# A change to a kernel

A Trainium2 kernel in Tile for eight cores. Each change is traced through the code before it is run; then its result is given, and at the end why.

## The inputs

From the reference program:

~~~python
kernel_name = 'mk_adaln_d1_jaxref_r8_2682d9'
_drawn_inputs = setup_float32
def setup_float32(seed: int=0):
    np.random.seed(seed)
    _w = jnp.asarray
    def _L0_attn_setup():
        import jax, jax.numpy as jnp
        import numpy as np
        DIM_IN, DIM_K, DIM_V, NH = (128, 128, 128, 16)
        DK, DV = (DIM_K // NH, DIM_V // NH)
        key = jax.random.key(0)
        kx, kq, kk, kv = jax.random.split(key, 4)
        x = jax.random.normal(kx, (4, 256, DIM_IN), dtype=jnp.float32)
        Wq = jax.random.normal(kq, (DIM_K, DIM_IN), dtype=jnp.float32) / np.sqrt(DIM_IN)
        Wk = jax.random.normal(kk, (DK, DIM_IN), dtype=jnp.float32) / np.sqrt(DIM_IN)
        Wv = jax.random.normal(kv, (DV, DIM_IN), dtype=jnp.float32) / np.sqrt(DIM_IN)
        return {'x': x, 'Wq': Wq, 'Wk': Wk, 'Wv': Wv}
    _L0_attn_in = _L0_attn_setup()
    def _L0_ffn_setup():
        import jax, jax.numpy as jnp
        import numpy as np
        TOP_K = 2
        key = jax.random.key(0)
        ks = jax.random.split(key, 6)
        B, T, H, E, F = (2, 256, 128, 8, 512)
        s = 0.02
        return {'hidden_states': jax.random.normal(ks[0], (B, T, H), dtype=jnp.float32), 'router_w': jax.random.normal(ks[1], (E, H), dtype=jnp.float32) * s, 'w1': jax.random.normal(ks[2], (E, F, H), dtype=jnp.float32) * s, 'b1': jax.random.normal(ks[3], (E, F), dtype=jnp.float32) * s, 'w2': jax.random.normal(ks[4], (E, H, F), dtype=jnp.float32) * s, 'b2': jax.random.normal(ks[5], (E, H), dtype=jnp.float32) * s}
    _L0_ffn_in = _L0_ffn_setup()
    _L0_c = _w((lambda *s: np.random.randn(*s).astype(np.float32) * 0.05)(8, 128))
    _L0_wmod = _w((lambda *s: np.random.randn(*s).astype(np.float32) * 0.05)(128, 6 * 128) * 128 ** (-0.5))
    _d = {'L0_attn_x': _L0_attn_in['x'], 'L0_attn_Wq': _L0_attn_in['Wq'], 'L0_attn_Wk': _L0_attn_in['Wk'], 'L0_attn_Wv': _L0_attn_in['Wv'], 'L0_ffn_router_w': _L0_ffn_in['router_w'], 'L0_ffn_w1': _L0_ffn_in['w1'], 'L0_ffn_b1': _L0_ffn_in['b1'], 'L0_ffn_w2': _L0_ffn_in['w2'], 'L0_ffn_b2': _L0_ffn_in['b2'], 'L0_c': _L0_c, 'L0_wmod': _L0_wmod}
    _x0 = _d['L0_attn_x']
    _d['L0_attn_x'] = jax.random.normal(jax.random.fold_in(jax.random.key(0), 1), (8, 512, 128), dtype=_x0.dtype)
    del _x0
    return _d
def setup_float32(seed=0):
    import zlib
    import numpy as np
    out = dict(_drawn_inputs(seed))
    spreads = {}
    factors = {'L0_ffn_router_w': 6.366,
     'L0_ffn_w1': 6.052,
     'L0_ffn_b1': 8.0,
     'L0_ffn_w2': 5.951,
     'L0_ffn_b2': 8.0}
    for name, (base, spread) in spreads.items():
        noise = np.random.default_rng([zlib.crc32(name.encode()), seed]).standard_normal(out[name].shape)
        drawn = base * np.exp(spread * noise) if base else spread * noise
        out[name] = jnp.asarray(drawn.astype(out[name].dtype))
    for name, factor in factors.items():
        out[name] = (out[name] * factor).astype(out[name].dtype)
    return out
def setup_inputs():
    return {k: jnp.asarray(v).astype(jnp.bfloat16) for k, v in setup_float32(0).items()}
~~~

## The kernel

This version passes the check below.

~~~python
import dataclasses
from concourse import mybir
import concourse.bass as bass
from concourse.masks import make_identity
AF = mybir.ActivationFunctionType
ALU = mybir.AluOpType
BF = mybir.dt.bfloat16
F32 = mybir.dt.float32
I32 = mybir.dt.int32
U32 = mybir.dt.uint32
SCALE = 8.0 ** -0.5
EPS = 1e-5
def input_shard_spec():
    cores = ("core_a", "core_b", "hbm")
    return {"L0_attn_x": (cores, None, None), "L0_c": (cores, None)}
def kernel(tc, ins, outs):
    nc = tc.nc
    out = outs[0]
    with (
        tc.tile_pool(name="const", bufs=1) as cp,
        tc.tile_pool(name="work", bufs=1) as wp,
        tc.tile_pool(name="pp", bufs=6) as pp,
        tc.tile_pool(name="ps_sc", bufs=3, space=bass.MemoryType.PSUM) as ps_sc,
        tc.tile_pool(name="ps_av", bufs=1, space=bass.MemoryType.PSUM) as ps_av,
        tc.tile_pool(name="ps_mm", bufs=1, space=bass.MemoryType.PSUM) as ps_mm,
    ):
        def mm_tile():
            return ps_mm.tile([128, 512], F32, name="mm")
        def av_tile():
            return ps_av.tile([128, 512], F32, name="av")
        def sc_tile():
            return ps_sc.tile([128, 1024], F32, name="sc")
        def body():
            nc.scalar.preload_act_table_set("natural_log_exp_and_others")
            xt = cp.tile([128, 4, 128], BF, name="xt")
            nc.sync.dma_start(out=xt[:], in_=ins["L0_attn_x"][0].rearrange("(p t) d -> p t d", t=4))
            c_col = cp.tile([128, 1], BF, name="c_col")
            nc.sync.dma_start(out=c_col[:], in_=ins["L0_c"][0:1, :].rearrange("o p -> p o"))
            wmod = cp.tile([128, 768], BF, name="wmod")
            nc.sync.dma_start(out=wmod[:], in_=ins["L0_wmod"][:, :])
            wkv = cp.tile([16, 128], BF, name="wkv")
            nc.sync.dma_start(out=wkv[0:8, :], in_=ins["L0_attn_Wk"][:, :])
            wq = cp.tile([128, 128], BF, name="wq")
            nc.sync.dma_start(out=wq[:], in_=ins["L0_attn_Wq"][:, :])
            nc.sync.dma_start(out=wkv[8:16, :], in_=ins["L0_attn_Wv"][:, :])
            rw = cp.tile([8, 128], BF, name="rw")
            nc.sync.dma_start(out=rw[:], in_=ins["L0_ffn_router_w"][:, :])
            b2n = cp.tile([8, 128], BF, name="b2n")
            nc.sync.dma_start(out=b2n[:], in_=ins["L0_ffn_b2"][:, :])
            w1t0 = cp.tile([128, 8, 512], BF, name="w1t0")
            w2t0 = cp.tile([128, 4, 8, 128], BF, name="w2t0")
            b1z = cp.tile([128, 8, 512], BF, name="b1z")
            ident = cp.tile([128, 128], BF, name="ident")
            make_identity(nc, ident[:])
            wqT = cp.tile([128, 152], BF, name="wqT")
            nc.gpsimd.memset(wqT[:, 128:152], 0.0)
            wkT = cp.tile([128, 128], BF, name="wkT")
            nc.gpsimd.memset(wkT[:], 0.0)
            vz = cp.tile([128, 4, 48], BF, name="vz")
            nc.gpsimd.memset(vz[:], 0.0)
            nc.gpsimd.memset(vz[:, :, 24:25], 1.0)
            epsc = cp.tile([128, 1], F32, name="epsc")
            nc.gpsimd.memset(epsc[:], EPS)
            identf = cp.tile([128, 128], F32, name="identf")
            nc.gpsimd.tensor_copy(identf[:], ident[:])
            mhalf = cp.tile([128, 2], F32, name="mhalf")
            nc.gpsimd.memset(mhalf[:], -0.5)
            iot = cp.tile([128, 8], F32, name="iot")
            nc.gpsimd.iota(iot[:], pattern=[[1, 8]], base=0, channel_multiplier=0, allow_small_or_imprecise_dtypes=True)
            pidx = cp.tile([128, 1], I32, name="pidx")
            nc.gpsimd.iota(pidx[:], pattern=[[1, 1]], base=0, channel_multiplier=1)
            econ = cp.tile([128, 128], F32, name="econ")
            nc.gpsimd.affine_select(econ[:], identf[:], pattern=[[0, 128]], compare_op=ALU.not_equal, fill=-1.0, base=-127, channel_multiplier=1)
            nc.gpsimd.memset(econ[:, 127:128], 0.0)
            onesf = cp.tile([128, 128], F32, name="onesf")
            nc.gpsimd.memset(onesf[:], 1.0)
            xn2f = [wp.tile([128, 2, 128], F32, name=f"xn2f{h}") for h in range(2)]
            wb = [wp.tile([128, 2, 128], BF, name=f"wb{h}") for h in range(2)]
            for h in range(2):
                nc.gpsimd.memset(xn2f[h][:, :, 127:128], 1.0)
                nc.gpsimd.memset(wb[h][:], 0.0)
            b2r = cp.tile([128, 128], BF, name="b2r")
            nc.gpsimd.memset(b2r[:], 0.0)
            nc.gpsimd.memset(b1z[:].rearrange("p e f -> p (e f)").bitcast(F32), 0.0)
            wg16 = cp.tile([128, 2, 128], BF, name="wg16")
            for a in range(2):
                base = wmod[:, 256 + 16 * a:256 + 16 * a + 128]
                nc.gpsimd.tensor_copy(
                    wg16[:, a, :].rearrange("p (g h d) -> p g h d", g=4, h=2),
                    dataclasses.replace(base, ap=[base.ap[0], [32, 4], [8, 2], [1, 16]]))
            w1r = ins["L0_ffn_w1"].rearrange("e f z -> (e f) z")
            w1o = w1t0[:].rearrange("p e f -> p (e f)").unsqueeze(1)
            for i in range(2):
                nc.sync.dma_start_transpose(out=w1o[:, :, 2048 * i:2048 * i + 2048], in_=w1r[2048 * i:2048 * i + 2048, :])
            w2r = ins["L0_ffn_w2"].rearrange("e h f -> (e h) f")
            w2o = w2t0[:].rearrange("p t e h -> p t (e h)")
            for i in range(2):
                nc.sync.dma_start_transpose(out=w2o[:, :, 512 * i:512 * i + 512], in_=w2r[512 * i:512 * i + 512, :])
            nc.sync.dma_start(out=b1z[127:128, :, :], in_=ins["L0_ffn_b1"].rearrange("(o e) f -> o e f", o=1))
            mv = wp.tile([128, 4, 2], F32, name="mv1")
            rs1 = wp.tile([128, 4], F32, name="rs1")
            lnv = wp.tile([128, 4], F32, name="lnv")
            def ln1_stats(a):
                for t in (2 * a, 2 * a + 1):
                    st = wp.tile([128, 6], F32, name=f"st1{t}")
                    nc.vector.bn_stats(st[:], xt[:, t, :])
                    nc.vector.bn_aggr(mv[:, t, :], st[:])
                s = slice(2 * a, 2 * a + 2)
                nc.scalar.activation(lnv[:, s], mv[:, s, 1], AF.Ln, bias=epsc[:])
                nc.scalar.activation(rs1[:, s], lnv[:, s], AF.Exp, scale=-0.5)
            ln1_stats(0)
            nc_ = wp.tile([128, 1], F32, name="nc_")
            nc.vector.tensor_scalar(nc_[:], c_col[:], -1.0, 80.0, op0=ALU.mult, op1=ALU.min)
            ec = wp.tile([128, 1], F32, name="ec")
            nc.scalar.activation(ec[:], nc_[:], AF.Exp)
            ec1 = wp.tile([128, 1], F32, name="ec1")
            nc.vector.tensor_scalar(ec1[:], ec[:], 1.0, None, op0=ALU.add)
            rc = wp.tile([128, 1], F32, name="rc")
            nc.vector.reciprocal(rc[:], ec1[:])
            sc = wp.tile([128, 1], BF, name="sc")
            nc.vector.tensor_tensor(sc[:], rc[:], c_col[:], op=ALU.mult)
            pw = av_tile()
            pwb = pw[:].bitcast(BF)
            nc.tensor.transpose(pwb[:, 128:144], wkv[:], ident[0:16, 0:16])
            nc.tensor.transpose(pwb[:, 0:128], wq[:], ident[:])
            wvT = cp.tile([128, 8], BF, name="wvT")
            nc.scalar.copy(
                wkT[:].rearrange("p (g d) -> p g d", g=4)[:, :, 0:8],
                pwb[:, 128:136].unsqueeze(1).to_broadcast([128, 4, 8]),
            )
            nc.scalar.copy(wqT[:, 0:128], pwb[:, 0:128])
            nc.scalar.copy(wvT[:], pwb[:, 136:144])
            pm = mm_tile()
            for i in range(2):
                nc.tensor.matmul(pm[:, i:i + 1], lhsT=wmod[:, 128 * i:128 * i + 128], rhs=sc[:], start=True, stop=True)
            sa = cp.tile([128, 1], F32, name="sa")
            ca1 = cp.tile([128, 1], F32, name="ca1")
            nc.vector.tensor_scalar(ca1[:], pm[:, 1:2], 1.0, None, op0=ALU.add)
            nc.vector.tensor_copy(sa[:], pm[:, 0:1])
            xn = wp.tile([128, 4, 128], BF, name="xn")
            hT = wp.tile([128, 512], BF, name="hT")
            def ln1_apply(a):
                pt = sc_tile()
                ptb = pt[:].bitcast(BF)
                for k in range(2):
                    t = 2 * a + k
                    nc.vector.tensor_scalar(xn[:, t, :], xt[:, t, :], mv[:, t, 0:1], rs1[:, t:t + 1], op0=ALU.subtract, op1=ALU.mult)
                    nc.tensor.transpose(ptb[:, 128 * k:128 * k + 128], xn[:, t, :], ident[:])
                nc.vector.tensor_scalar(hT[:, 256 * a:256 * a + 256], ptb[:, 0:256], ca1[:], sa[:], op0=ALU.mult, op1=ALU.add)
            ln1_apply(0)
            ln1_stats(1)
            kT = wp.tile([128, 512], BF, name="kT")
            qT = [wp.tile([128, 512], BF, name=f"qT{j}") for j in range(4)]
            def proj(o, w, half):
                nc.tensor.matmul(o, lhsT=w, rhs=hT[:, 256 * half:256 * half + 256], start=True, stop=True)
            def wqv(j):
                return wqT[:, 8 * j:8 * j + 128]
            p0 = mm_tile()
            proj(p0[:, 0:256], wkT[:], 0)
            proj(p0[:, 256:512], wqv(0), 0)
            nc.vector.tensor_copy(kT[:, 0:256], p0[:, 0:256])
            nc.scalar.copy(qT[0][:, 0:256], p0[:, 256:512])
            ln1_apply(1)
            pexp = {}
            def scores(u):
                half, j, ktp = u // 8, (u % 8) // 2, u % 2
                tl = [sc_tile(), sc_tile()]
                for k in range(2):
                    kt = 2 * ktp + k
                    for g in range(4):
                        gp, gi = divmod(g, 2)
                        nc.tensor.matmul(
                            tl[gp][:, 512 * gi + 256 * k:512 * gi + 256 * k + 256],
                            lhsT=kT[32 * g:32 * g + 8, 128 * kt:128 * kt + 128],
                            rhs=qT[j][32 * g:32 * g + 8, 256 * half:256 * half + 256],
                            start=True, stop=True,
                        )
                ps = []
                for gp in range(2):
                    p = pp.tile([128, 1024], BF, name="p")
                    nc.scalar.activation(p[:], tl[gp][:], AF.Exp, scale=SCALE)
                    ps.append(p)
                pexp[u] = ps
            def av(u, pav):
                j, ktp = (u % 8) // 2, u % 2
                a, hh = divmod(j, 2)
                ps = pexp.pop(u)
                for k in range(2):
                    kt = 2 * ktp + k
                    for g in range(4):
                        gp, gi = divmod(g, 2)
                        nc.tensor.matmul(
                            pav[32 * g:32 * g + 32, 256 * a:256 * a + 256],
                            lhsT=vz[:, kt, 16 - 16 * hh:48 - 16 * hh],
                            rhs=ps[gp][:, 512 * gi + 256 * k:512 * gi + 256 * k + 256],
                            start=(hh == 0 and kt == 0), stop=(hh == 1 and kt == 3),
                            skip_group_check=True,
                            tile_position=(0, 32 * g),
                        )
            gate16 = cp.tile([128, 2], F32, name="gate16")
            gbc = cp.tile([128, 1], F32, name="gbc")
            cb1 = cp.tile([128, 1], F32, name="cb1")
            sb_ = cp.tile([128, 1], F32, name="sb_")
            qb = cp.tile([128, 128], BF, name="qb")
            qf = cp.tile([128, 128], F32, name="qf")
            dgb = cp.tile([128, 128], F32, name="dgb")
            gbB = cp.tile([128, 128], F32, name="gbB")
            rwT = cp.tile([128, 8], F32, name="rwT")
            rwQ = cp.tile([128, 8], F32, name="rwQ")
            w1T = cp.tile([128, 8, 512], BF, name="w1T")
            w2T = cp.tile([128, 8, 4, 128], BF, name="w2T")
            def t_k1q1():
                p = av_tile()
                proj(p[:, 0:256], wkT[:], 1)
                proj(p[:, 256:512], wqv(1), 0)
                nc.vector.tensor_copy(kT[:, 256:512], p[:, 0:256])
                nc.vector.tensor_copy(qT[1][:, 0:256], p[:, 256:512])
            def t_vq2():
                p = mm_tile()
                for kt in range(4):
                    nc.tensor.matmul(p[:, 8 * kt:8 * kt + 8], lhsT=hT[:, 128 * kt:128 * kt + 128], rhs=wvT[:], start=True, stop=True)
                proj(p[:, 256:512], wqv(2), 0)
                nc.vector.tensor_copy(vz[:, :, 16:24], p[:, 0:32].rearrange("p (k d) -> p k d", k=4))
                nc.vector.tensor_copy(qT[2][:, 0:256], p[:, 256:512])
            def t_q3():
                p = mm_tile()
                proj(p[:, 0:256], wqv(3), 0)
                pb = p[:].bitcast(BF)
                nc.tensor.transpose(pb[:, 512:520], rw[:], ident[0:8, 0:8])
                nc.vector.tensor_copy(qT[3][:, 0:256], p[:, 0:256])
                nc.vector.tensor_copy(rwT[:], pb[:, 512:520])
            def t_mod():
                p = mm_tile()
                for a in range(2):
                    nc.tensor.matmul(p[:, a:a + 1], lhsT=wg16[:, a, :], rhs=sc[:], start=True, stop=True)
                for o, i in ((2, 5), (3, 3), (4, 4)):
                    nc.tensor.matmul(p[:, o:o + 1], lhsT=wmod[:, 128 * i:128 * i + 128], rhs=sc[:], start=True, stop=True)
                md = wp.tile([128, 5], F32, name="md")
                nc.vector.tensor_copy(md[:], p[:, 0:5])
                nc.vector.tensor_scalar(cb1[:], md[:, 4:5], 1.0, None, op0=ALU.add)
                g3 = md[:, 0:3]
                sgn = wp.tile([128, 3], F32, name="sgn")
                nc.vector.tensor_scalar(sgn[:], g3, 0.0, 2.0, op0=ALU.is_ge, op1=ALU.mult)
                ngm = wp.tile([128, 3], F32, name="ngm")
                nc.vector.tensor_scalar(ngm[:], g3, -1.0, 0.25, op0=ALU.mult, op1=ALU.max)
                mag = wp.tile([128, 3], F32, name="mag")
                nc.vector.tensor_tensor(mag[:], g3, ngm[:], op=ALU.max)
                gt = wp.tile([128, 3], F32, name="gt")
                nc.vector.scalar_tensor_tensor(gt[:], sgn[:], -1.0, mag[:], op0=ALU.add, op1=ALU.mult)
                pm8 = wp.tile([128, 1], I32, name="pm8")
                nc.vector.tensor_scalar(pm8[:], pidx[:], 8, None, op0=ALU.bitwise_and)
                msk = wp.tile([128, 1], F32, name="msk")
                nc.vector.tensor_scalar(msk[:], pm8[:], 0, None, op0=ALU.is_equal)
                gm = wp.tile([128, 2], F32, name="gm")
                nc.vector.tensor_scalar(gm[:], gt[:, 0:2], 1.0, msk[:], op0=ALU.subtract, op1=ALU.mult)
                nc.vector.tensor_scalar(gate16[:], gm[:], 1.0, None, op0=ALU.add)
                nc.vector.tensor_copy(gbc[:], gt[:, 2:3])
                nc.vector.tensor_copy(sb_[:], md[:, 3:4])
                nc.vector.tensor_scalar(qf[:], econ[:], cb1[:], None, op0=ALU.mult)
                nc.vector.tensor_copy(qf[:, 127:128], sb_[:])
                nc.vector.tensor_copy(qb[:], qf[:])
                nc.vector.tensor_scalar(dgb[:], identf[:], gbc[:], None, op0=ALU.mult)
            def t_q4(j):
                p = mm_tile()
                proj(p[:, 0:256], wqv(j), 1)
                proj(p[:, 256:512], wqv(j + 1), 1)
                nc.vector.tensor_copy(qT[j][:, 256:512], p[:, 0:256])
                nc.vector.tensor_copy(qT[j + 1][:, 256:512], p[:, 256:512])
            def t_gbrw():
                p = mm_tile()
                nc.tensor.matmul(p[:, 0:128], lhsT=onesf[:], rhs=dgb[:], start=True, stop=True)
                nc.tensor.matmul(p[:, 128:136], lhsT=qf[:], rhs=rwT[:], start=True, stop=True)
                nc.vector.tensor_copy(gbB[:], p[:, 0:128])
                nc.vector.tensor_copy(rwQ[:], p[:, 128:136])
                nc.vector.tensor_tensor(b2r[0:8, :], b2n[:], gbB[0:8, :], op=ALU.mult)
                for e in range(8):
                    nc.gpsimd.tensor_tensor(
                        w2T[:, e, :, :], w2t0[:, :, e, :],
                        gbB[:].unsqueeze(1).to_broadcast([128, 4, 128]), op=ALU.mult)
            def t_w1(e):
                p = mm_tile()
                nc.tensor.matmul(p[:], lhsT=qb[:], rhs=w1t0[:, e, :], start=True, stop=True)
                nc.vector.tensor_tensor(w1T[:, e, :], p[:], b1z[:, e, :], op=ALU.add)
            accS = [wp.tile([128, 2, 256], F32, name=f"accS{h}") for h in range(2)]
            x1 = [wp.tile([128, 2, 128], F32, name=f"x1{h}") for h in range(2)]
            xTb = [wp.tile([128, 256], BF, name=f"xTb{h}") for h in range(2)]
            xTf = [wp.tile([128, 256], F32, name=f"xTf{h}") for h in range(2)]
            acc = [wp.tile([128, 2, 128], F32, name=f"acc{h}") for h in range(2)]
            wts = [wp.tile([128, 2, 8], F32, name=f"wts{h}") for h in range(2)]
            def post_evac(h, pav, a):
                nc.vector.tensor_scalar(accS[h][:, a, :], pav[:, 256 * a:256 * a + 256], gate16[:, a:a + 1], None, op0=ALU.mult)
            def post1(h, pt):
                pv = pt.rearrange("p (t g a q) -> p t g a q", t=2, g=4, a=2)
                for t in range(2):
                    for a in range(2):
                        nc.tensor.transpose(pv[:, t, :, a, :], accS[h][:, a, 128 * t:128 * t + 128], identf[:])
                ph = pt.rearrange("p (s q) -> p s q", q=16)
                rec = wp.tile([128, 32], F32, name=f"rec{h}")
                nc.vector.reciprocal(rec[:].unsqueeze(2), ph[:, :, 8:9])
                at = wp.tile([128, 32, 8], F32, name=f"at{h}")
                nc.vector.tensor_tensor(at[:], ph[:, :, 0:8], rec[:].unsqueeze(2).to_broadcast([128, 32, 8]), op=ALU.mult)
                nc.vector.tensor_tensor(
                    x1[h][:].rearrange("p a b -> p (a b)"), at[:].rearrange("p a b -> p (a b)"),
                    xt[:, 2 * h:2 * h + 2, :].rearrange("p a b -> p (a b)"), op=ALU.add)
                mv2 = wp.tile([128, 2, 2], F32, name=f"mv2{h}")
                for t in range(2):
                    st = wp.tile([128, 6], F32, name=f"st2{h}{t}")
                    nc.vector.bn_stats(st[:], x1[h][:, t, :])
                    nc.vector.bn_aggr(mv2[:, t, :], st[:])
                ve = wp.tile([128, 2], F32, name=f"ve{h}")
                nc.vector.tensor_scalar(ve[:], mv2[:, :, 1], EPS, None, op0=ALU.add)
                rs = wp.tile([128, 2], F32, name=f"rs2{h}")
                nc.gpsimd.tensor_tensor(rs[:], ve[:], mhalf[:], op=ALU.pow)
                for t in range(2):
                    nc.vector.tensor_scalar(xn2f[h][:, t, 0:127], x1[h][:, t, 0:127], mv2[:, t, 0:1], rs[:, t:t + 1], op0=ALU.subtract, op1=ALU.mult)
            def post2(h, pt):
                for t in range(2):
                    nc.tensor.transpose(pt[:, 128 * t:128 * t + 128], xn2f[h][:, t, :], identf[:])
                nc.vector.tensor_copy(xTb[h][:], pt[:, 0:256])
                nc.vector.tensor_copy(xTf[h][:], pt[:, 0:256])
            def post3(h, pt, use_exp):
                for t in range(2):
                    nc.tensor.matmul(pt[:, 8 * t:8 * t + 8], lhsT=xTf[h][:, 128 * t:128 * t + 128], rhs=rwQ[:], start=True, stop=True)
                lg = wp.tile([128, 2, 8], F32, name=f"lg{h}")
                nc.vector.tensor_copy(lg[:].rearrange("p a b -> p (a b)"), pt[:, 0:16])
                mx = wp.tile([128, 2, 8], F32, name=f"mx{h}")
                ix = wp.tile([128, 2, 8], U32, name=f"ix{h}")
                for t in range(2):
                    nc.vector.max_with_indices(mx[:, t, :], ix[:, t, :], lg[:, t, :])
                df = wp.tile([128, 2], F32, name=f"df{h}")
                nc.vector.tensor_tensor(df[:].unsqueeze(2), mx[:, :, 1:2], mx[:, :, 0:1], op=ALU.subtract)
                ixf = wp.tile([128, 2, 8], F32, name=f"ixf{h}")
                nc.vector.tensor_copy(ixf[:].rearrange("p a b -> p (a b)"), ix[:].rearrange("p a b -> p (a b)"))
                w01 = wp.tile([128, 2, 2], F32, name=f"w01{h}")
                tw = wp.tile([128, 2], F32, name=f"tw{h}")
                if use_exp:
                    nc.scalar.activation(tw[:], df[:], AF.Exp)
                    e1 = wp.tile([128, 2], F32, name=f"e1{h}")
                    nc.vector.tensor_scalar(e1[:], tw[:], 1.0, None, op0=ALU.add)
                    nc.vector.reciprocal(w01[:, :, 0], e1[:])
                    nc.vector.tensor_tensor(w01[:, :, 1], w01[:, :, 0], tw[:], op=ALU.mult)
                else:
                    nc.scalar.activation(tw[:], df[:], AF.Tanh, scale=0.5)
                    nc.vector.tensor_scalar(w01[:, :, 0], tw[:], -0.5, 0.5, op0=ALU.mult, op1=ALU.add)
                    nc.vector.tensor_scalar(w01[:, :, 1], tw[:], 0.5, 0.5, op0=ALU.mult, op1=ALU.add)
                for t in range(2):
                    w0 = wp.tile([128, 8], F32, name=f"wa_{h}_{t}")
                    nc.vector.tensor_scalar(w0[:], iot[:], ixf[:, t, 0:1], w01[:, t, 0:1], op0=ALU.is_equal, op1=ALU.mult)
                    w1_ = wp.tile([128, 8], F32, name=f"wc_{h}_{t}")
                    nc.vector.tensor_scalar(w1_[:], iot[:], ixf[:, t, 1:2], w01[:, t, 1:2], op0=ALU.is_equal, op1=ALU.mult)
                    nc.vector.tensor_tensor(wts[h][:, t, :], w0[:], w1_[:], op=ALU.add)
                nc.vector.tensor_copy(wb[h][:, :, 0:8], wts[h][:])
            wbT = [wp.tile([128, 256], BF, name=f"wbT{h}") for h in range(2)]
            def post4(h, pt):
                ptb = pt.bitcast(BF)
                for t in range(2):
                    nc.tensor.transpose(ptb[:, 128 * t:128 * t + 128], wb[h][:, t, :], ident[:])
                nc.vector.tensor_copy(wbT[h][:], ptb[:, 0:256])
            def post5(h, pt):
                for t in range(2):
                    nc.tensor.matmul(pt[:, 128 * t:128 * t + 128], lhsT=wbT[h][:, 128 * t:128 * t + 128], rhs=b2r[:], start=True, stop=True)
                nc.vector.tensor_tensor(acc[h][:].rearrange("p a b -> p (a b)"), pt[:, 0:256], x1[h][:].rearrange("p a b -> p (a b)"), op=ALU.add)
            pavs = {}
            misc = {
                1: [t_q3],
                2: [t_mod],
                3: [lambda: t_q4(0)],
                4: [lambda: t_q4(2), lambda: post_evac(0, pavs[0], 0)],
                5: [t_gbrw, lambda: t_w1(0)],
                6: [lambda: t_w1(1)],
                7: [lambda: t_w1(2)],
                8: [lambda: post_evac(0, pavs[0], 1), lambda: t_w1(3)],
                9: [lambda: post1(0, mm_tile()[:])],
                10: [lambda: t_w1(4)],
                11: [lambda: post2(0, mm_tile()[:])],
                12: [lambda: post3(0, mm_tile()[:], True), lambda: post_evac(1, pavs[1], 0)],
                13: [lambda: t_w1(5)],
                14: [lambda: post4(0, mm_tile()[:])],
                15: [lambda: post5(0, mm_tile()[:]), lambda: t_w1(6)],
            }
            scores(0)
            t_k1q1()
            t_vq2()
            for u in range(16):
                if u + 1 < 16:
                    scores(u + 1)
                if u >= 1:
                    h = (u - 1) // 8
                    if h not in pavs:
                        pavs[h] = av_tile()[:]
                    av(u - 1, pavs[h])
                for f in misc.get(u, []):
                    f()
            nc.scalar.preload_act_table_set("gelu_and_others")
            av(15, pavs[1])
            post_evac(1, pavs[1], 1)
            outb = cp.tile([128, 4, 128], BF, name="outb")
            ges = {}
            def moe_a(h, e):
                ph = sc_tile()
                for ft in range(4):
                    nc.tensor.matmul(ph[:, 256 * ft:256 * ft + 256], lhsT=w1T[:, e, 128 * ft:128 * ft + 128], rhs=xTb[h][:], start=True, stop=True)
                g_ = pp.tile([128, 1024], BF, name="p")
                nc.scalar.activation(g_[:], ph[:], AF.Gelu)
                ges[(h, e)] = g_
            def moe_b(h, e):
                g_ = ges.pop((h, e))
                po = (mm_tile() if e % 2 == 0 else av_tile())[:]
                for t in range(2):
                    for ft in range(4):
                        nc.tensor.matmul(po[:, 128 * t:128 * t + 128], lhsT=g_[:, 256 * ft + 128 * t:256 * ft + 128 * t + 128], rhs=w2T[:, e, ft, :], start=(ft == 0), stop=(ft == 3))
                for t in range(2):
                    dst = outb[:, 2 * h + t, :] if e == 7 else acc[h][:, t, :]
                    nc.vector.scalar_tensor_tensor(dst, po[:, 128 * t:128 * t + 128], wts[h][:, t, e:e + 1], acc[h][:, t, :], op0=ALU.mult, op1=ALU.add)
            seq = [(h, e) for h in range(2) for e in range(8)]
            post_tasks = {
                0: [lambda: post1(1, sc_tile()[:, 0:512])],
                1: [lambda: t_w1(7)],
                3: [lambda: post2(1, sc_tile()[:, 0:512])],
                4: [lambda: post3(1, sc_tile()[:, 0:512], False)],
                6: [lambda: post4(1, sc_tile()[:, 0:512])],
                7: [lambda: post5(1, sc_tile()[:, 0:512])],
            }
            moe_a(*seq[0])
            for i, s in enumerate(seq):
                if i + 1 < len(seq):
                    moe_a(*seq[i + 1])
                for f in post_tasks.get(i, []):
                    f()
                moe_b(*s)
            return outb
        with tc.manual_schedule():
            outb = body()
        every = wp.tile([128, 8, 512], BF, name="every")
        with tc.collective(replica_groups=[list(range(8))], shared_outs=[every[:]], sems=1) as cc:
            (recv,) = cc.sems
            cc.remote_dma_broadcast_einops(every[:], outb[:].rearrange("p a b -> p (a b)"), remote_sem=recv, repeat="R p f -> S p R f")
            cc.wait_inc(recv, 16, acquire=[every[:]])
        nc.sync.dma_start(out=out.rearrange("r (p t) d -> p r (t d)", t=4), in_=every[:])
~~~

## The check

Each version is built for the chip and then run in the instruction-level simulator with its race detector on. The run must end, and the outputs must be finite and agree with the reference within bounds. A version can fail by a data race, a semaphore race, a deadlock, NaN or inf, wrong values, a read of memory that it has not written, or a refusal by the build. The simulator fills memory that was never written with NaN and refuses most reads of bytes that still belong to an earlier tile. Tile gives a tile its slot at its first write; tiles of one tag take their slots in the order in which the code first writes them, while other ready work may be reordered; a deadlock over slots is found when the kernel is built.

## Change 1, to the kernel above

~~~diff
--- before.py
+++ after.py
@@ -209,6 +209,7 @@
             rwQ = cp.tile([128, 8], F32, name="rwQ")
             w1T = cp.tile([128, 8, 512], BF, name="w1T")
             w2T = cp.tile([128, 8, 4, 128], BF, name="w2T")
+            hold = []
             def t_k1q1():
                 p = av_tile()
                 proj(p[:, 0:256], wkT[:], 1)
@@ -224,13 +225,14 @@
                 nc.vector.tensor_copy(qT[2][:, 0:256], p[:, 256:512])
             def t_q3():
                 p = mm_tile()
+                hold.append(p)
                 proj(p[:, 0:256], wqv(3), 0)
                 pb = p[:].bitcast(BF)
                 nc.tensor.transpose(pb[:, 512:520], rw[:], ident[0:8, 0:8])
                 nc.vector.tensor_copy(qT[3][:, 0:256], p[:, 0:256])
                 nc.vector.tensor_copy(rwT[:], pb[:, 512:520])
             def t_mod():
-                p = mm_tile()
+                p = hold.pop()[:, 384:512]
                 for a in range(2):
                     nc.tensor.matmul(p[:, a:a + 1], lhsT=wg16[:, a, :], rhs=sc[:], start=True, stop=True)
                 for o, i in ((2, 5), (3, 3), (4, 4)):
@@ -362,21 +364,21 @@
                 nc.vector.tensor_tensor(acc[h][:].rearrange("p a b -> p (a b)"), pt[:, 0:256], x1[h][:].rearrange("p a b -> p (a b)"), op=ALU.add)
             pavs = {}
             misc = {
-                1: [t_q3],
-                2: [t_mod],
-                3: [lambda: t_q4(0)],
-                4: [lambda: t_q4(2), lambda: post_evac(0, pavs[0], 0)],
-                5: [t_gbrw, lambda: t_w1(0)],
+                1: [t_q3, t_mod],
+                2: [lambda: t_q4(0)],
+                3: [lambda: t_q4(2)],
+                4: [t_gbrw],
+                5: [lambda: t_w1(0)],
                 6: [lambda: t_w1(1)],
                 7: [lambda: t_w1(2)],
-                8: [lambda: post_evac(0, pavs[0], 1), lambda: t_w1(3)],
+                8: [lambda: post_evac(0, pavs[0], 0), lambda: post_evac(0, pavs[0], 1), lambda: t_w1(3)],
                 9: [lambda: post1(0, mm_tile()[:])],
                 10: [lambda: t_w1(4)],
-                11: [lambda: post2(0, mm_tile()[:])],
-                12: [lambda: post3(0, mm_tile()[:], True), lambda: post_evac(1, pavs[1], 0)],
-                13: [lambda: t_w1(5)],
-                14: [lambda: post4(0, mm_tile()[:])],
-                15: [lambda: post5(0, mm_tile()[:]), lambda: t_w1(6)],
+                11: [lambda: t_w1(5)],
+                12: [lambda: post2(0, mm_tile()[:])],
+                13: [lambda: post3(0, mm_tile()[:], True)],
+                14: [lambda: t_w1(6)],
+                15: [lambda: post4(0, mm_tile()[:])],
             }
             scores(0)
             t_k1q1()
@@ -393,6 +395,7 @@
                     f()
             nc.scalar.preload_act_table_set("gelu_and_others")
             av(15, pavs[1])
+            post_evac(1, pavs[1], 0)
             post_evac(1, pavs[1], 1)
             outb = cp.tile([128, 4, 128], BF, name="outb")
             ges = {}
@@ -415,21 +418,23 @@
             seq = [(h, e) for h in range(2) for e in range(8)]
             post_tasks = {
                 0: [lambda: post1(1, sc_tile()[:, 0:512])],
-                1: [lambda: t_w1(7)],
                 3: [lambda: post2(1, sc_tile()[:, 0:512])],
                 4: [lambda: post3(1, sc_tile()[:, 0:512], False)],
                 6: [lambda: post4(1, sc_tile()[:, 0:512])],
                 7: [lambda: post5(1, sc_tile()[:, 0:512])],
             }
             moe_a(*seq[0])
+            t_w1(7)
+            moe_a(*seq[1])
+            post5(0, av_tile()[:])
             for i, s in enumerate(seq):
-                if i + 1 < len(seq):
+                if 2 <= i + 1 < len(seq):
                     moe_a(*seq[i + 1])
+                moe_b(*s)
                 for f in post_tasks.get(i, []):
                     f()
-                moe_b(*s)
             return outb
-        with tc.manual_schedule():
+        with tc.manual_schedule(engines={mybir.EngineType.PE, mybir.EngineType.Activation}):
             outb = body()
         every = wp.tile([128, 8, 512], BF, name="every")
         with tc.collective(replica_groups=[list(range(8))], shared_outs=[every[:]], sems=1) as cc:
~~~

### Trace

1. Hunks in order.
 - `hold = []`: a Python list, no memory.
 - `t_q3` appends its `mm` tile. `t_mod` uses `hold.pop()[:, 384:512]` of it instead of a fresh `mm` tile (one bank, pool bufs=1).
 - `misc`: `t_mod` joins trip 1; `t_q4`, `t_gbrw` and `t_w1(0)` shift; `post_evac(0, pavs[0], 0)` goes from trip 4 to 8; `post2/3/4(0)` shift later; `post5(0)` and `post_evac(1, pavs[1], 0)` leave the table.
 - After `av(15, pavs[1])`: `post_evac(1, pavs[1], 0)` is added.
 - MoE head: `t_w1(7)`, `moe_a(*seq[1])` and `post5(0, av_tile()[:])` precede the loop; the loop guard becomes `2 <= i + 1`; `moe_b` precedes the post tasks. Tags `sc`, `mm`, `av`, `p`.
 - `manual_schedule(engines={PE, Activation})`: only these two engines keep code order; DVE, Pool and SP are scheduled by Tile.

2. The shared `mm` tile. `t_q3` writes fp32 columns 0:256, and `pb[:, 512:520]` in bf16 is fp32 columns 256:260. `t_mod` writes 384:389. The ranges are disjoint. The slice has 128 columns, and `p[:, a:a + 1]` through `p[:, 0:5]` stay within it. Legality: matmul output remains fp32 in one bank.

3. Does a `start=True` in `t_mod` spoil `t_q3`'s results? The Trainium skill's PSUM page says that the first matmul of a group clears written bits over the bank's written quadrants, not the data. Each of the five columns is a single start-and-stop matmul, and the projection and transpose are also single. No partial sum is open, so nothing is lost.

4. Can DVE read columns 0:256 while PE writes 384? `nc.vector.tensor_copy(qT[3][:, 0:256], p[:, 0:256])` and the `rwT` copy come before the `t_mod` matmuls in the code, and Tile serializes two engines on one bank of one tensor. PE waits there for the two copies. Those copies need only `t_q3`'s PE work, so no cycle forms. The next `mm` first write is `t_q4(0)` in trip 2, after `t_mod`'s only PSUM read, `nc.vector.tensor_copy(md[:], p[:, 0:5])`. The tile is popped exactly once.

5. Inputs of the earlier `t_mod`. `wg16` is written by Pool from `wmod` before the loop, `sc` by DVE before `pm`. PE may stall longer, but Pool's copy depends only on the `wmod` DMA. Its outputs `qf`, `dgb`, `qb` are written in trip 1 and first read by `t_gbrw` in trip 4 and `t_w1(0)` in trip 5. `rwT` comes from trip 1 too.

6. `qT` second halves. `scores(8)` is called at u=7 with j=0; `t_q4(0)` ran at u=2 and `t_q4(2)` at u=3. First halves: `scores(4)` at u=3 needs `qT[2]` from `t_vq2`; `scores(6)` at u=5 needs `qT[3]` from trip 1. All are written before being read.

7. Late `post_evac(0, pavs[0], 0)`. Units 0-3 accumulate columns 0:256, units 4-7 columns 256:512. At unit 4, `start=(hh == 0 and kt == 0)` clears the bits of the whole bank in each quadrant. Is the a=0 sum damaged? Its last matmul, hh=1 kt=3 of unit 3, precedes on PE, whose matmuls complete in program order, and the data survive. No later matmul writes 0:256 in that tile. At u=8 `av(7, pavs[0])` has been issued before both evacuations, so DVE reads complete sums. The next `av` tile is first written by `av(8)` at u=9, after both reads in the code. For h=1, `av(15)` comes first, then both evacuations, then `post1(1)`, which reads `accS[1]`.

8. `mm` order by trip: 8 `t_w1(3)`, 9 `post1(0)`, 10 `t_w1(4)`, 11 `t_w1(5)`, 12 `post2(0)`, 13 `post3(0)`, 14 `t_w1(6)`, 15 `post4(0)`, then `t_w1(7)`, `moe_b(0,0)`. Each helper takes its tile, writes and evacuates it in one call, so one slot suffices. The chain `xn2f` (9), `xTf` (12), `wb` (13), `wbT` (15) runs forward.

9. ACT tables. `post3(0, ..., True)` issues Exp at trip 13, while `preload_act_table_set("gelu_and_others")` stands after trip 15; ACT is in the manual set, so that order holds. Could this Exp block PE for ever? It waits on DVE, which waits on `post3` matmuls placed after `av(12)`. PE's `scores(15)` comes later. ACT's work for `scores(14)` comes before it. No loop. In the tail only Gelu and the unchanged Tanh follow.

10. `p` slots. At trip u, units u-1, u and u+1 are live: 3 × 2 = 6 of 6 before `av(u-1)` pops one, as the six buffers allow. After `av(15)` none remain; the MoE keeps at most two `g_` live at the head, and again two in each middle trip.

11. MoE head. `moe_a(0,0)` and `moe_a(0,1)` take two `sc` tiles, needing `xTb[0]` (trip 12) and `w1T` experts 0 and 1 (trips 5, 6). `post5(0, av_tile()[:])` reuses the `av` slot; the last reads of `pavs[1]` precede it in the code. It writes `acc[0]` before `moe_b(0,0)` reads it. Loop i=0: guard 2 <= 1 is false, so nothing is issued twice; `moe_b(0,0)`, then `post1(1)` on `sc`. i=1: `moe_a(0,2)`, `moe_b(0,1)` on `av`. i=14 issues `moe_a(1,7)`; i=15 issues none. Every `ges` key is made once and popped once.

12. h=1 chain with tasks after `moe_b`: `post2(1)` ends i=3 and `xTb[1]` is read by `moe_a(1,0)` at i=7. `post5(1)` ends i=7 and `moe_b(1,0)` is at i=8. `post3(1)` fills `wts[1]` at i=4. `w1T[:, 7]` is read at i=6. `sc` tiles each get evacuated by ACT or DVE without needing a later tile; three slots of two banks, plus `mm` and `av`, make eight banks.

13. Releasing DVE, Pool and SP from code order. Are there orderings only code order supplied? `vz` memset then column 24, the `b1z` memset then the DMA into partition 127, and `econ` then its column 127 are overlapping writes of the same tiles, which Tile tracks. All four `dma_start_transpose` calls are on SP, one stream. Slots of `mm`, `av`, `sc` and `p` are first written by PE or ACT, both still in code order, and `wp` and `cp` names are distinct, so freed engines cannot invert slot order. How the `engines` argument is handled is not printed, and no verdict rests on it.

14. Weighing. No fault was found. The riskiest access is `t_mod`'s write into `t_q3`'s bank, closed by Tile's same-bank serialization and by single-matmul groups. The delayed evacuation closes because `start` clears bits, not data. The forecast is that the version should pass, the residual risk being the mixed scheduling mode.

Verdict before the run: it passes the check (chance of passing: 83 in 100).

### Result

The version passed the check.

## Why change 1 passed

A near version read memory that it had not written, or went out of bounds:

~~~text
concourse.bass_interp.WorkerFailure: Worker process crashed during simulation: 1 (exit code 1), 2 (exit code 1), 3 (exit code 1), 4 (exit code 1), 5 (exit code 1), 6 (exit code 1), 7 (exit code 1), 8 (exit code 1)
Worker 1 raised RuntimeError: Attempt to read data for sbuf tensor acc1_269 (id: 76) accessed memory that's uninitialized
(The other workers' errors are in this exception's `raised`, and on stderr.)
~~~

From that version to this one:

~~~diff
--- before.py
+++ after.py
@@ -420,7 +420,7 @@
                 0: [lambda: post1(1, sc_tile()[:, 0:512])],
                 3: [lambda: post2(1, sc_tile()[:, 0:512])],
-                5: [lambda: post3(1, sc_tile()[:, 0:512], False)],
-                7: [lambda: post4(1, sc_tile()[:, 0:512])],
-                8: [lambda: post5(1, sc_tile()[:, 0:512])],
+                4: [lambda: post3(1, sc_tile()[:, 0:512], False)],
+                6: [lambda: post4(1, sc_tile()[:, 0:512])],
+                7: [lambda: post5(1, sc_tile()[:, 0:512])],
             }
             moe_a(*seq[0])
~~~

The place that could most easily have broken is the move of post tasks behind `moe_b` in the MoE loop. After that move, trip i runs `moe_b(*s)` first, so a task keyed i is ready only for the `moe_b` of trip i+1.

`seq[8]` is `(1, 0)`, so `moe_b(1, 0)` runs in trip 8. It reads `acc[h][:, t, :]` with h=1, and `post5` makes the first write of that tile.

The near version keyed `post5(1)` at 8, after the `moe_b(1, 0)` of the same trip. The read therefore came before any write in code order, and the simulator reported that `acc1_269` "accessed memory that's uninitialized". That name matches `acc[1]`, created as `acc{h}`.

The line `7: [lambda: post5(1, sc_tile()[:, 0:512])]` puts the write at the end of trip 7, one trip before the read. The keys 4 and 6 place `post3` and `post4` ahead of it. `wts[1]` is filled at the end of trip 4. In the near version `post3` at 5 was also early enough for `wts[1]`, so `acc[1]` is the buffer that failed.

The deciding rule is how Tile orders accesses: a dependency follows the order in which the code writes and reads, so a read coded before the first write has no producer to wait for.

The trace in hindsight. The forecast was right. Step 12 decided it: "`post5(1)` ends i=7 and `moe_b(1,0)` is at i=8". That is exactly the margin the near version lacked.

The last step named `t_mod`'s write into the shared bank as the riskiest access; the near version's failure shows the one-trip margin on `acc[1]` was the tighter place, though step 12 had closed it.

Recounted: the pexp peak of 6 tiles, two per unit over three units, and eight PSUM banks both hold. One detail of step 1 is false: it lists `t_w1(0)` among the tasks that shift, but `t_w1(0)` stays in trip 5. The expert tasks that move within `misc` are `t_w1(5)`, from 13 to 11, and `t_w1(6)`, from 15 to 14. Steps 5 and 8 use the right trips, so the verdict is not touched.

Steps 9 and 13 rested on unprinted handling of `engines`, although step 13 says that no verdict does; the pass settles in the simulator that this mixed mode builds and runs, and nothing about the chip.

To carry over. When tasks keyed by loop trip are moved from before the consumer to after it in the same trip, recheck each key: the first write of every buffer that those tasks write and the consumer reads must now fall at least one trip before the consumer's first read of it.
